# A change to a kernel

A Trainium2 kernel in raw Bass. Each change is traced through the code before it is run; then its result is given, and at the end why.

## The inputs

From the reference program:

~~~python
kernel_name = 'mk_seq_preln_d4_jaxref_r8_244b53'
~~~

The reference program's inputs, by name, type and shape:

~~~text
L0_attn_x: float32 [1, 2048, 128]
L0_attn_W_Q: float32 [16, 64, 128]
L0_attn_b_Q: float32 [16, 64]
L0_attn_W_K: float32 [16, 64, 128]
L0_attn_b_K: float32 [16, 64]
L0_attn_W_V: float32 [16, 64, 128]
L0_attn_b_V: float32 [16, 64]
L0_attn_W_O: float32 [16, 128, 64]
L0_attn_b_O: float32 [128]
L0_ffn_wg: float32 [128, 8]
L0_ffn_W: float32 [8, 128, 128]
L0_ffn_b: float32 [8, 128]
L1_attn_w_q: float32 [128, 1024]
L1_attn_w_k: float32 [128, 1024]
L1_attn_w_v: float32 [128, 1024]
L1_attn_w_u: float32 [1024, 128]
L1_attn_b_u: float32 [128]
L1_ffn_W_r: float32 [128, 128]
L1_ffn_W_k: float32 [128, 128]
L1_ffn_W_v: float32 [128, 128]
L1_ffn_mu_r: float32 [128]
L1_ffn_mu_k: float32 [128]
L2_attn_q_weight: float32 [128, 16, 8]
L2_attn_v_weight: float32 [128, 16, 8]
L2_attn_out_w: float32 [128, 128]
L2_attn_out_b: float32 [128]
L2_ffn_W1: float32 [512, 128]
L2_ffn_b1: float32 [512]
L2_ffn_W2: float32 [128, 512]
L2_ffn_b2: float32 [128]
L3_attn_ext_w1: float32 [5, 128, 64]
L3_attn_ext_b1: float32 [5, 64]
L3_attn_ext_w2: float32 [5, 64]
L3_attn_ext_b2: float32 [5]
L3_attn_qkv_w: float32 [128, 3072]
L3_attn_out_w: float32 [1024, 128]
L3_attn_out_b: float32 [128]
L3_attn_faw: float32 [16, 5]
L3_ffn_w1: float32 [512, 128]
L3_ffn_b1: float32 [512]
L3_ffn_w2: float32 [128, 512]
L3_ffn_b2: float32 [128]
~~~

## The kernel

This version passes the check below. Parts that the changes do not touch are left out, as marked.

~~~python
from contextlib import ExitStack
import numpy as np
import concourse.bass as bass
from concourse import mybir
F32 = mybir.dt.float32
F32R = mybir.dt.float32r
BF16 = mybir.dt.bfloat16
ALU = mybir.AluOpType
ACT = mybir.ActivationFunctionType
AX = mybir.AxisListType
P = 128
T = 2048
D = 128
NT = T // P
CH = 512
NC = T // CH
TPC = CH // P
HEADS, DH = 16, 64
PAIRS = HEADS // 2
QUADS = PAIRS // 2
E_EXP = 8
CAP = T // E_EXP
FF = 512
NJ = FF // P
# ... lines 25 to 31 left out
NF, FH = 5, 64
ROW_M, ROW_B, ROW_R, ROW_C = 0, 2, 4, 11
MAXB, OUT, MISC = 4, 6, 7
RING = 8
def at_least(engine, sem, value):
    if not (isinstance(value, int) and value <= 0):
# ... lines 38 to 45 stand in the diff
        for i in range(1, QUADS - 1):
            stage(i, 0, (True, True, True), main=True, prep=True, tail=True)
            stage(i, 1, (True, True, True), main=True, prep=True, tail=True)
    else:
        with fori(1, QUADS - 1) as i:
            stage(i, 0, (True, True, True), main=True, prep=True, tail=True)
            stage(i, 1, (True, True, True), main=True, prep=True, tail=True)
    stage(QUADS - 1, 0, (True, True, True), main=True, prep=True, tail=True)
    stage(QUADS - 1, 1, (True, True, True), main=True, prep=False, tail=True)
class Layer:
    def __init__(self, n, causal, scale, biased, featured):
        self.n, self.causal, self.scale = n, causal, scale
        self.biased, self.featured = biased, featured
        self.loads = 2 if biased else 1
        self.rows = 4 if featured else 0
        self.steps = []
        for c in range(NC):
            for j in range(0, TPC * (c + 1) if causal else NT, 2):
                two = [(jj, max(jj - TPC * c, 0) * P if causal else 0, causal and jj >= TPC * c) for jj in (j, j + 1)]
# ... lines 65 to 69 left out
        for k, (c, two) in enumerate(self.steps):
# ... lines 71 to 79 left out
        self.base = 0 if causal else 1
        self.units = []
        if featured:
            self.units.append([("tile0",)])
# ... lines 84 to 97 left out
        self.U = len(self.units)
        self.relus_to, self.tops_to = [0], [0]
        for u in self.units:
            plain = u[0][0] == "tile0"
            self.relus_to.append(self.relus_to[-1] + (0 if plain else 1))
            self.tops_to.append(self.tops_to[-1] + (1 if plain else 2 * len(u)))
        self.NR, self.NTOP = self.relus_to[-1], self.tops_to[-1]
        last_at = 8 if causal else 20
        full = [u for u in range(self.U) if self.units[u][0][0] != "tile0"]
        self.unit_at = {u: last_at - (len(full) - 1 - n_) for n_, u in enumerate(full)}
        if featured:
            self.unit_at[0] = self.unit_at[1]
        if causal:
            self.qk = [("Q", 0), ("K", 0), ("Q", 1), ("K", 1), ("K", 2), ("Q", 2), ("Q", 3), ("K", 3)]
            qk_at, v_at = (0, 1, 5, 6, 11, 12, 16, 18), (5, 6, 11, 12)
            mt_at, den_at, v_slot, wait = (-5, -3, 3, 10), (4, 8, 14, 21), 1, 3
        else:
            self.qk = [("K", 0), ("K", 1), ("K", 2), ("K", 3), ("Q", 0), ("Q", 1), ("Q", 2), ("Q", 3)]
            qk_at, v_at = (0, 1, 3, 4, 5, 8, 9, 11), (12, 13, 16, 17)
            mt_at, den_at, v_slot, wait = (-2, 6, 14, 22), (10, 18, 26, 34), 0, 4
        op_at = [k + wait + 1 for k in den_at]
        self.jobs = [(k - self.K, 0, kind, c) for k, (kind, c) in zip(qk_at, self.qk)]
        self.jobs += [(k - self.K, v_slot, "V", c) for c, k in enumerate(v_at)]
# ... lines 121 to 126 stand in the diff
    def here(self, items, k, main, prep, tail):
        found = []
        for item in items:
            for rel, on in ((0, main), (1, prep), (-1, tail)):
                if on and item[0] == k - rel * self.K:
                    found.append((item[1], rel, *item[2:]))
        return sorted(found, key=lambda f: f[0])
# ... lines 134 to 139 stand in the diff
            if found:
                return found[-1]
        return None
    def qk_index(self, kind, c):
        return self.qk.index((kind, c))
    def qk_needed(self, t):
        last = t // TPC if self.causal else NC - 1
        return max([self.qk_index("Q", t // TPC)] + [self.qk_index("K", c) for c in range(last + 1)]) + 1
    def chunk_units(self, c):
        return max(u for u, segs in enumerate(self.units) for g in segs
                   if g[0] == "seg" and g[1] // TPC == c and g[6]) + 1
    def k_needed(self, t):
# ... lines 152 to 157 stand in the diff
            return ctx.enter_context(nc.sbuf_tensor(name, shape, dt))
        def sem(name):
            return ctx.enter_context(nc.semaphore(name))
        x = sb("x", [P, NT, D])
        yT = sb("yT", [P, T + 2])
        Qh = [sb(f"Qh_{p}", [P, T], F32R) for p in range(2)]
        Ql = [sb(f"Ql_{p}", [P, T], F32R) for p in range(2)]
        Kh = [sb(f"Kh_{p}", [P, T], F32R) for p in range(2)]
        Kl = [sb(f"Kl_{p}", [P, T], F32R) for p in range(2)]
        Kd = [sb(f"Kd_{p}", [P, T // 2], F32R) for p in range(2)]
        V = [sb(f"V_{p}", [P, NT, P]) for p in range(2)]
        auxQ = [sb(f"auxQ_{p}", [P, T], BF16) for p in range(2)]
        auxK = sb("auxK", [P, T], BF16)
        work = sb("work", [P, 2 * RING, CH])
# ... lines 172 to 178 stand in the diff
        oN = sb("oN", [P, CH])
        den = sb("den", [P, CH])
        dcomp = sb("dcomp", [16, CH // 8])
        rcomp = sb("rcomp", [16, CH // 8])
        rden = sb("rden", [P, CH])
        wqk = [sb(f"wqk_{p}", [P, 2 * P]) for p in range(2)]
        wv = [sb(f"wv_{p}", [P, P]) for p in range(2)]
        wo = [sb(f"wo_{p}", [P, D]) for p in range(2)]
        bqk = sb("bqk", [P, 2, 2])
        bvT = sb("bvT", [P, PAIRS])
        ident = sb("ident", [P, P])
        masks = sb("masks", [P, 6, P], BF16)
        negb = sb("negb", [P, CH], BF16)
        selq = sb("selq", [P, P], BF16)
        mk0 = sb("mk0", [P, P], BF16)
        before = sb("before", [P, P])
# ... lines 195 to 230 left out
        wo_all = work[:, 12:14, :].rearrange("p a (u d) -> p (a u) d", d=D)
        bv_all = work[:, 14:16, :].rearrange("p a (u d) -> p (a u) d", d=P)
        masks_in = work[:, 0:2, :].rearrange("p a q -> p (a q)")
# ... lines 234 to 239 stand in the diff
        dve_step = sem("dve_step")
        consts_ready = sem("consts_ready")
        bv_ready = sem("bv_ready")
# ... lines 243 to 246 left out
        yt_ready = sem("yt_ready")
# ... lines 248 to 279 left out
        A[2]["bias_in"] = sem("bias_in")
        aux_ready = sem("aux_ready")
        aux_in = sem("aux_in")
        cleared, masks_ready = sem("cleared"), sem("masks_ready")
# ... lines 284 to 319 left out
        def _(sp):
# ... lines 321 to 324 left out
            def attention(L):
                s = A[L.n]
                K = L.K
                def load_pair(h, p):
                    sp.dma_start(wqk[p][:], a[f"wqk_{L.n}"][:, bass.ds(h * 2 * P, 2 * P)]).then_inc(s["wqk_in"], 16)
                    if L.biased:
                        sp.dma_start(bqk[:, p, :], a["L0_bqk"][bass.ds(h * P, P), :]).then_inc(s["wqk_in"], 16)
                    sp.dma_start(wv[p][:], a[f"wv_{L.n}"][:, bass.ds(h * P, P)]).then_inc(s["wv_in"], 16)
                def load_out(h, p):
                    sp.dma_start(wo[p][:], a[wouts[L.n]][bass.ds(h * P, P), :]).then_inc(s["wo_in"], 16)
                def load_bias(h, p):
                    for h2 in range(2):
                        sp.dma_start(bT[p][h2 * TPC:(h2 + 1) * TPC, :, :],
                                     brow_dram[bass.ds(2 * h + h2, 1), :].rearrange("o (c r q) -> (o r) c q", c=NC, r=TPC))\
                            .then_inc(s["bias_in"], 16)
                        sp.dma_start(auxQ[p][h2 * DH + ROW_B:h2 * DH + ROW_B + 2, :],
                                     bparts_dram[bass.ds(2 * h + h2, 1), :, :].rearrange("o m t -> (o m) t"))\
                            .then_inc(s["bias_in"], 16)
                def max_rows(h, c, p):
                    sp.wait_ge(s["mt_ready"], NC * h + c + 1)
                    at_least(sp, s["mrow_done"], 64 * (NC * h + c))
                    for h2 in range(2):
                        for m in range(2):
                            row = h2 * DH + ROW_M + m
                            sp.dma_start(auxQ[p][row:row + 1, c * CH:(c + 1) * CH].rearrange("o (r q) -> o r q", q=P),
                                         mrow[h2 * TPC:(h2 + 1) * TPC, c % 2, m, :]).then_inc(s["mrow_done"], 16)
                def sums_out(h, c):
                    sp.wait_ge(s["den_ready"], NC * h + c + 1)
                    for h2 in range(2):
                        sp.dma_start(dcomp[h2 * 8:(h2 + 1) * 8, :],
                                     den[h2 * DH:h2 * DH + 1, :].rearrange("o (r q) -> o r q", r=8)).then_inc(s["comp_in"], 16)
                def inverse_in(h, c):
                    sp.wait_ge(s["inv_ready"], NC * h + c + 1)
                    sp.dma_start(rden_dram.rearrange("h (r q) -> (h r) q", r=8), rcomp[:]).then_inc(s["inv_out"], 16)
                    sp.wait_ge(s["inv_out"], 16 * (NC * h + c + 1))
                    for h2 in range(2):
                        sp.dma_start(rden[head(h2), :], rden_dram[h2:h2 + 1, :].to_broadcast([DH, CH])).then_inc(s["rden_in"], 16)
                def stage(i, p, prev, main, prep, tail):
                    n = 2 * i + p
                    par = {0: p, 1: 1 - p, -1: 1 - p}
                    loads_next = n + 2 < PAIRS
                    for k in range(K):
                        if k == 0:
                            if main and loads_next:
                                sp.wait_ge(s["wqk_in"], 16 * L.loads * (n + 2))
                                sp.wait_ge(s["wv_in"], 16 * (n + 2))
                                if L.causal:
                                    sp.wait_ge(s["lo_ready"], 8 * n + 8)
# ... lines 373 to 380 stand in the diff
                        if k == 8 and main and prep:
                            at_least(sp, s["op_ready"], NC * n)
                            load_out(n + 1, 1 - p)
                        for _, rel, kind, c in L.here(L.jobs, k, main, prep, tail):
                            if kind == "mt":
                                max_rows(n + rel, c, par[rel])
                            elif kind == "den":
                                sums_out(n + rel, c)
# ... lines 389 to 399 stand in the diff
            sp.wait_ge(A[0]["x_added"], NC * PAIRS)
            attention(LAYERS[1])
            sp.wait_ge(A[1]["x_added"], NC * PAIRS)
            sp.wait_ge(F[0]["f_psum"], NC)
            sp.dma_start(work[:, 8:8 + NC, :].rearrange("p c q -> p (c q)"), a["c_aux"]).then_inc(aux_in, 16)
            for c in range(NC):
                sp.wait_ge(br_ready, c + 1)
                sp.dma_start(brow_dram[:, c * CH:(c + 1) * CH], brow).then_inc(br_out, 16)
                sp.wait_ge(bp_ready, 2 * c + 2)
                sp.dma_start(bparts_dram[:, :, c * CH:(c + 1) * CH], bparts).then_inc(br_out, 16)
            sp.wait_ge(br_out, 32 * NC)
            sp.wait_ge(aux_ready, 1)
            attention(LAYERS[2])
            sp.wait_ge(F[1]["f_used"], NC)
            sp.dma_start(out.rearrange("b (t p) d -> p (b t) d", p=P), x[:]).then_inc(out_done, 16)
            sp.wait_ge(out_done, 16)
        @block.tensor
        def _(pe):
            def layernorm(k):
                for t in range(NT):
                    pe.wait_ge(yn_ready, k * NT + t + 1)
                    mm = pe.transpose(ps[:, t // TPC, (t % TPC) * P:(t % TPC + 1) * P],
                                      work[:, t // TPC, (t % TPC) * P:(t % TPC + 1) * P], ident[:])
                    if t % TPC == TPC - 1:
                        mm.then_inc(yt_psum, 1)
            def attention(L):
                s = A[L.n]
                K, U = L.K, L.U
                def mm(o, w, m, start, stop):
                    return pe.matmul(o, w, m, start=start, stop=stop, skip_group_check=True)
                def released(kind, h, c):
                    if kind in ("Q", "K"):
                        pe.wait_ge(s["lo_ready"], 8 * h + L.qk_index(kind, c) + 1)
                    elif kind == "V":
                        pe.wait_ge(s["v_ready"], NC * h + c + 1)
                    elif kind == "mt":
                        pe.wait_ge(s["mv_ready"], 2 * NC * h + 2 * c + 1)
                    elif kind == "den":
# ... lines 438 to 461 stand in the diff
                            ins = mm(ps[head(h2), MISC, :], ones[:, 0:DH], acc[:, c % 2, h2, :], True, True)
                        ins.then_inc(s["den_psum"], 1)
                    else:
                        if c == 0:
# ... lines 466 to 473 stand in the diff
                    j, q0, diag = tiles[two]
                    at_least(pe, s["p_ready"], 2 * K * n + 2 * k - 1 + two)
                    keys = slice(j * P, (j + 1) * P)
# ... lines 477 to 482 left out
                    if diag:
                        for m in range(2):
                            for h2 in range(2):
# ... lines 486 to 501 stand in the diff
                        odd = L.causal and ends and t % 2 == 0
                        w = (nb - 1 if odd else nb) * P
                        if w:
# ... lines 505 to 542 stand in the diff
                    c, tiles = L.steps[k]
                    if k == L.first[c]:
                        at_least(pe, s["o_ready"], NC * n + c)
# ... lines 546 to 552 left out
                def stage(i, p, prev, main, prep, tail):
# ... lines 554 to 559 left out
                    def jobs(k, slot):
# ... lines 561 to 566 left out
                    for k in range(K):
                        units = L.unit_here(k, main, prep)
# ... lines 569 to 577 left out
                        for u, rel in units:
                            if L.units[u][0][0] == "tile0":
                                if L.featured:
                                    pe.wait_ge(s["bias_in"], 64 * (n + rel) + 64)
# ... lines 582 to 585 left out
                            if L.units[u][0][0] != "tile0":
# ... lines 587 to 590 left out
                        elif tail and k == 0:
                            values(n - 1, 1 - p, K - 1)
                        jobs(k, 1)
# ... lines 594 to 600 stand in the diff
                released(kind, last, c)
                job("den", last, NC - 1, 1)
                released("den", last, NC - 1)
                job("op", last, NC - 1, 1)
            def experts():
                pe.wait_ge(yt_ready, 2 * NC)
                pe.wait_ge(const_in, 16 * N_CONST)
                for t in range(NT):
                    mm = pe.matmul(ps[:, 0, t * E_EXP:(t + 1) * E_EXP], yv[:, t * P:(t + 1) * P], wg[:],
                                   start=True, stop=True)
                mm.then_inc(lg_ready, 1)
# ... lines 612 to 616 left out
                for t in range(NT):
                    pe.transpose(ps[0:E_EXP, 3 + t % 2, 0:P], small[:, 5, t, :], ident[:]).then_inc(cT_psum, 1)
# ... lines 619 to 621 left out
            def expert_tile(t):
                if t >= 2:
                    pe.wait_ge(x_exp, E_EXP * (t - 2) + E_EXP)
                b0 = 6 if t % 2 == 0 else 0
# ... lines 626 to 630 left out
            def channel_mix():
                for c in range(NC):
# ... lines 633 to 636 left out
                    for t in range(TPC):
                        mm = pe.matmul(ps[:, c % 2, t * P:(t + 1) * P],
# ... lines 639 to 645 left out
            def mix_out(c):
                pe.wait_ge(k_ready, c + 1)
                for t in range(TPC):
                    mm = pe.matmul(ps[:, 4 + c, t * P:(t + 1) * P], work[:, 4 + c, t * P:(t + 1) * P], wmix[:, 2, :],
                                   start=True, stop=True)
                mm.then_inc(mo_psum, 1)
            def l2_attention():
# ... lines 653 to 658 left out
                for c in range(NC):
                    pe.wait_ge(yt_ready, 4 * NC + c + 1)
                    for t in range(TPC):
                        mm = pe.matmul(ps[:, c, t * P:(t + 1) * P], yv[:, (c * TPC + t) * P:(c * TPC + t + 1) * P],
# ... lines 663 to 679 left out
            def mlp_out(n, c):
                s = F[n]
                pe.wait_ge(s["h_ready"], NJ * (c + 1))
                for t in range(TPC):
                    for j in range(NJ):
                        mm = pe.matmul(ps[:, 4 + c, t * P:(t + 1) * P], work[:, j * 4 + c, t * P:(t + 1) * P],
                                       wm[:, 2 * n + 1, j * P:(j + 1) * P], start=(j == 0), stop=(j == NJ - 1))
                mm.then_inc(s["f_psum"], 1)
            def weights():
# ... lines 689 to 691 left out
                for m in range(2):
                    for j in range(NJ):
                        mm = pe.transpose(ps[:, 1 + m, j * P:(j + 1) * P], work[:, 4 + m, j * P:(j + 1) * P], ident[:])
                    mm.then_inc(wT_psum, 1)
                pe.wait_ge(bv_ready, 1)
                for u in range(PAIRS):
                    mm = pe.matmul(ps[:, 7, 0:D], bv_all[:, u, :], wo_all[:, u, :], start=(u == 0), stop=(u == PAIRS - 1))
                mm.then_inc(gam_psum, 1)
            def features():
# ... lines 701 to 703 left out
                for c in range(NC):
                    for m in range(3):
                        M = P if m < 2 else FH
# ... lines 707 to 711 left out
                    for m in range(3):
                        M = P if m < 2 else FH
                        mm = pe.matmul(ps[0:NF, 3, :], w2b[0:M, m, :], work[0:M, m, :], start=(m == 0), stop=(m == 2))
                    mm.then_inc(ft_psum, 1)
# ... lines 716 to 720 left out
            pe.wait_ge(const_in, 16 * N_CONST)
            pe.wait_ge(consts_ready, 1)
            weights()
# ... lines 724 to 736 stand in the diff
            layernorm(4)
            l2_attention()
            layernorm(5)
# ... lines 740 to 747 left out
        def _(act):
            def layernorm(k):
                act.wait_ge(var_ready, k + 1)
                act.activation(sd[:], stats[:, :, 0], ACT.Sqrt).then_inc(sd_ready, 1)
                for c in range(NC):
                    act.wait_ge(yt_psum, k * NC + c + 1)
                    act.activation(yv[:, c * CH:(c + 1) * CH], bank(c), ACT.Copy).then_inc(yt_ready, 1)
            def attention(L):
                s = A[L.n]
                K, U = L.K, L.U
                def copy_out(h, c):
                    act.wait_ge(s["pv_done"], K * h + L.end[c])
                    at_least(act, s["on_ready"], NC * h + c - 1)
                    act.activation(oT[:, c % 2, :], bank(OUT), ACT.Copy).then_inc(s["o_ready"], 1)
                def sums(h, c):
# ... lines 763 to 777 stand in the diff
                def stage(i, p, prev, main, prep, tail):
                    n = 2 * i + p
                    par = {0: p, 1: 1 - p, -1: 1 - p}
                    for k in range(K):
                        jobs = L.here(L.jobs, k, main, prep, tail)
                        if main:
                            for two in range(2):
                                q0 = L.steps[k][1][two][1]
                                e = (2 * k + two) % RING
                                act.wait_ge(s["st_ready"], 2 * K * n + 2 * k + two + 1)
                                back = k - RING // 2
                                summed = L.sums_to[back + 1] if back >= 0 else L.sums_to[K + back + 1] - L.NS
                                at_least(act, s["acc_ready"], L.NS * n + summed)
                                at_least(act, s["pv_done"], K * n + back + 1)
                                act.activation(work[:, 2 * e:2 * e + 2, q0:CH], ps[:, 2 * two:2 * two + 2, q0:CH], ACT.Exp,
                                               scale=L.scale).then_inc(s["p_ready"], 1)
                        for sl, rel, kind, c in jobs:
                            if sl == 0:
                                job(kind, n + rel, c, par[rel])
                        for u, rel in L.unit_here(k, main, prep):
                            if L.units[u][0][0] != "tile0":
                                h = n + rel
                                w = L.units[u][-1][2] + L.units[u][-1][4] * P
                                act.wait_ge(s["md_ready"], L.NR * h + L.relus_to[u] + 1)
                                act.activation(over[:, :, 0:w], ps[:, MAXB:MAXB + 2, 0:w], ACT.Relu).then_inc(s["relu_ready"], 1)
                        for sl, rel, kind, c in jobs:
                            if sl == 1:
# ... lines 805 to 811 stand in the diff
            attention(LAYERS[0])
            layernorm(1)
# ... lines 814 to 823 left out
            for c in range(NC):
                act.wait_ge(r_psum, c + 1)
                act.activation(work[:, 8 + c, :], bank(c % 2), ACT.Sigmoid).then_inc(r_ready, 1)
                act.wait_ge(k_psum, c + 1)
                act.activation(work[:, 12 + c, :], bank(2 + c % 2), ACT.Relu).then_inc(kr_ready, 1)
# ... lines 829 to 837 left out
            for c in range(NC):
                for m in range(3):
                    M = P if m < 2 else FH
# ... lines 841 to 843 left out
                    act.activation(work[0:M, m, :], ps[0:M, m, :], ACT.Gelu, bias=bext[0:M, m:m + 1]).then_inc(ft_ready, 1)
# ... lines 845 to 853 left out
            for m in range(NC * NJ):
                act.wait_ge(F[1]["h_psum"], m + 1)
                c, j = m // NJ, m % NJ
                act.activation(work[:, j * 4 + c, :], bank(m % 4), ACT.Gelu, bias=b1[:, 1, j:j + 1]).then_inc(F[1]["h_ready"], 1)
        @block.gpsimd
        def _(pool):
            for p in range(2):
                pool.memset(auxQ[p][:], 0.0)
# ... lines 862 to 867 stand in the diff
                pool.memset(auxK[h2 * DH:h2 * DH + ROW_R, :], 1.0)
                pool.memset(negb[h2 * DH:h2 * DH + 1, :], -BIG)
                pool.memset(selq[h2 * DH:h2 * DH + 1, 0:NREG], 1.0).then_inc(cleared, 1)
            pool.wait_ge(cleared, 3)
        @block.vector
        def _(dve):
# ... lines 874 to 893 left out
                    dve.wait_ge(yn_ready, (k + 1) * NT)
                    link(dve.tensor_tensor(x[:], x[:], obias[:, bias:bias + 1, :].to_broadcast([P, NT, D]), ALU.add))
# ... lines 896 to 915 stand in the diff
                            dve.scalar_tensor_tensor(mval[:], top, -1.0, bT[p][:, c, :], ALU.mult, ALU.subtract)\
                                .then_inc(s["mv_ready"], 1)
                        else:
                            dve.tensor_scalar(mval[:], top, -1.0, None, ALU.mult).then_inc(s["mv_ready"], 1)
# ... lines 920 to 932 left out
                def normalise(h, c):
# ... lines 934 to 936 left out
                    dve.tensor_tensor(oN[:], oT[:, c % 2, :], rden[:], ALU.mult).then_inc(s["on_ready"], 1)
                def add(n, k):
                    c, tiles = L.steps[k]
                    slots = [2 * ((2 * k + two) % RING) for two in range(2)]
                    done = L.NS * n + L.sums_to[k]
                    for m, op in enumerate(L.sums[k]):
                        if op[0] == "pair":
# ... lines 944 to 946 left out
                            dve.tensor_tensor(acc[:, c % 2, :, q0:CH], work[:, slots[0]:slots[0] + 2, q0:CH],
                                              work[:, slots[1]:slots[1] + 2, q0:CH], ALU.add).then_inc(s["acc_ready"], 1)
# ... lines 949 to 951 left out
                        else:
                            _, two, q0 = op
                            o = acc[:, c % 2, :, q0:CH]
# ... lines 955 to 965 stand in the diff
                    for _, t, col, b, nb, begins, ends in L.units[u]:
                        w = nb * P
                        for h2 in range(2):
                            start = LOWEST if begins else mpart[:, 1, h2, t:t + 1]
                            if L.featured and t == 0 and begins:
# ... lines 971 to 977 stand in the diff
                    par = {0: p, 1: 1 - p, -1: 1 - p}
                    for k in range(K):
                        jobs = L.here(L.jobs, k, main, prep, tail)
                        units = L.unit_here(k, main, prep)
                        for u, rel in units:
                            if L.units[u][0][0] == "tile0":
                                tops(n + rel, u)
                        if main:
                            add(n, k)
                        for sl, rel, kind, c in jobs:
                            if sl == 0:
                                job(kind, n + rel, c, par[rel])
                        for _, rel, kind, c in L.here(L.later, k, main, prep, tail):
                            if kind == "inv":
                                inverse(n + rel, c)
                            else:
                                normalise(n + rel, c)
                        for sl, rel, kind, c in jobs:
                            if sl == 1:
                                job(kind, n + rel, c, par[rel])
# ... lines 998 to 1004 stand in the diff
                dve.wait_ge(s["x_added"], NC * PAIRS)
            def abs_sum(o, w):
                return dve.tensor_reduce(o, w, AX.X, ALU.add, apply_absolute_value=True)
# ... lines 1008 to 1155 left out
            dve.tensor_copy(masks[:].rearrange("p m q -> p (m q)"), masks_in[:, 0:6 * P]).then_inc(masks_ready, 1)
            dve.wait_ge(masks_ready, 1)
            dve.tensor_scalar(mu[:, 2:4], mu[:, 0:2], -1.0, 1.0, ALU.mult, ALU.add)
# ... lines 1159 to 1164 stand in the diff
            experts()
            link(dve.memset(bqk[:], 0.0))
            layernorm(2, bias=1)
# ... lines 1168 to 1226 left out
    tiles = lambda w: w.reshape(NJ, P, D).transpose(1, 0, 2).reshape(P, FF)
# ... lines 1228 to 1250 left out
~~~

## The check

Each version is built for the chip and then run in the instruction-level simulator with its race detector on. The run must end, and the outputs must be finite and agree with the reference within bounds. A version can fail by a data race, a semaphore race, a deadlock, NaN or inf, wrong values, a read of memory that it has not written, or a refusal by the build. The simulator fills memory that was never written with NaN and refuses most reads of bytes that still belong to an earlier tile. The race detector takes semaphore waits and drains, with what follows from them, as order. Queue order serves between TensorE's matmuls and transposes, except in the row-tile case below; on another engine it does not order a compute instruction's write after an earlier compute instruction's read, whatever the distance. It also counts as data races, when nothing orders them, two engines on one PSUM bank and 32-partition quadrant, reads included; two matmuls from different row tiles of one tiling mode into one bank and quadrant; and two Pool instructions in which different Q7 cores both read or both write the same 16 partitions, the cores being counted from each operand's start partition. A wait on an engine's compute instruction covers its earlier compute instructions. Most reads of SBUF or PSUM bytes last written under another tensor's name are refused, padding included.

## Change 1, to the kernel above

~~~diff
--- before.py
+++ after.py
@@ -38,8 +38,8 @@
         engine.wait_ge(sem, value)
 def head(h2):
     return slice(h2 * DH, (h2 + 1) * DH)
-def each_stage(fori, stage):
-    stage(-1, 1, (False, False, False), main=False, prep=True, tail=False)
+def each_stage(fori, opening, stage):
+    opening()
     stage(0, 0, (False, True, False), main=True, prep=True, tail=False)
     stage(0, 1, (True, True, False), main=True, prep=True, tail=True)
     if fori is None:
@@ -121,6 +121,25 @@
         self.jobs += [(k, 0, "mt", c) for c, k in enumerate(mt_at)]
         self.jobs += [(k, 0, "den", c) for c, k in enumerate(den_at)]
         self.jobs += [(k, 0, "op", c) for c, k in enumerate(op_at)]
+        early = [u for u in range(self.U) if self.unit_at[u] < 0]
+        mts = [c for c, k in enumerate(mt_at) if k < 0]
+        self.opening, units = [], list(early)
+        ahead = 2 if causal else 5
+        others = self.qk[ahead:] + [("V", c) for c in range(NC)]
+        for kind, c in self.qk[:ahead]:
+            self.opening.append(("job", kind, c))
+        if featured:
+            self.opening.append(("unit", units.pop(0)))
+        while units or others or mts:
+            while mts and (not units or units[0] >= self.chunk_units(mts[0])):
+                self.opening.append(("job", "mt", mts.pop(0)))
+            ready = not others or all(self.qk_needed(g[1]) <= 8 - sum(o[0] != "V" for o in others)
+                                      for u in units[:1] for g in self.units[u])
+            if units and ready:
+                self.opening.append(("unit", units.pop(0)))
+            if others:
+                self.opening.append(("job", *others.pop(0)))
+        self.n_open = len(early)
         self.later = [(k + 1, 1, "inv", c) for c, k in enumerate(den_at)]
         self.later += [(k + wait, 1, "mul", c) for c, k in enumerate(den_at)]
         self.copies = [(k, 2, "out", c) for c, k in enumerate(self.end)]
@@ -134,6 +153,15 @@
     def unit_here(self, k, main, prep):
         return [(u, rel) for u in range(self.U) for rel, on in ((0, main), (1, prep))
                 if on and self.unit_at[u] == k - rel * self.K]
+    def opening_items(self):
+        jobs, units = 0, 0
+        for item in self.opening:
+            if item[0] == "job":
+                yield (*item, jobs % 4)
+                jobs += 1
+            else:
+                yield (*item, None, MAXB + 2 * (units % 2))
+                units += 1
     def last_job(self, main, prep, tail):
         for k in reversed(range(self.K)):
             found = self.here(self.jobs, k, main, prep, tail)
@@ -152,6 +180,7 @@
         return (t // TPC if self.causal else NC - 1) + 1
 LAYERS = [Layer(0, False, 0.125, True, False), Layer(1, True, 1.0 / 64, False, False),
           Layer(2, False, 0.125, False, True)]
+LN_OF = [0, 2, 6]
 def program(nc, a, out):
     with ExitStack() as ctx:
         def sb(name, shape, dt=F32):
@@ -172,7 +201,7 @@
         acc = sb("acc", [P, 2, 2, CH])
         over = sb("over", [P, 2, CH])
         mpart = sb("mpart", [P, 2, 2, NT])
-        mcol = sb("mcol", [P, NC, 2 * TPC])
+        mcol = sb("mcol", [P, NC, DH])
         mval = sb("mval", [2 * TPC, P])
         mrow = sb("mrow", [2 * TPC, 2, 2, P], BF16)
         oT = sb("oT", [P, 2, CH])
@@ -234,6 +263,8 @@
         ps = ctx.enter_context(nc.psum_tensor("ps", [P, 8, CH], F32))
         def bank(b):
             return ps[:, b, :]
+        def excess_of(b):
+            return over if b == MAXB else work[:, 2 * RING - 2:2 * RING, :]
         yv = yT[:, 1:T + 1]
         const_in = sem("const_in")
         x_in = sem("x_in")
@@ -373,8 +404,6 @@
                                 else:
                                     sp.wait_ge(s["v_ready"], NC * n + NC)
                                 load_pair(n + 2, p)
-                            if not main:
-                                load_out(n + 1, 1 - p)
                         if k == 1 and prep and L.featured:
                             at_least(sp, s["st_ready"], 2 * K * n)
                             load_bias(n + 1, 1 - p)
@@ -389,11 +418,18 @@
                         for _, rel, kind, c in L.here(L.later, k, main, prep, tail):
                             if kind == "inv":
                                 inverse_in(n + rel, c)
-                load_pair(0, 0)
-                sp.wait_ge(s["wqk_in"], 16 * L.loads)
-                sp.wait_ge(s["wv_in"], 16)
-                load_pair(1, 1)
-                each_stage(None, stage)
+                def opening():
+                    load_pair(0, 0)
+                    load_out(0, 0)
+                    if L.featured:
+                        load_bias(0, 0)
+                    sp.wait_ge(s["wqk_in"], 16 * L.loads)
+                    sp.wait_ge(s["wv_in"], 16)
+                    load_pair(1, 1)
+                    for what, kind, c, b in L.opening_items():
+                        if what == "job" and kind == "mt":
+                            max_rows(0, c, 0)
+                each_stage(None, opening, stage)
                 sums_out(PAIRS - 1, NC - 1)
                 inverse_in(PAIRS - 1, NC - 1)
             attention(LAYERS[0])
@@ -438,24 +474,26 @@
                         pe.wait_ge(s["den_ready"], NC * h + c + 1)
                     else:
                         pe.wait_ge(s["x_added"], NC * h + c + 1)
-                def job(kind, h, c, p):
+                def job(kind, h, c, p, b=MISC):
                     if kind in ("Q", "K"):
                         if (kind, c) == L.qk[0]:
                             pe.wait_ge(s["wqk_in"], 16 * L.loads * h + 16 * L.loads)
-                        cols = slice(0, P) if kind == "Q" else slice(P, 2 * P)
-                        pe.matmul(bank(MISC), wqk[p][:, cols], yv[:, c * CH:(c + 1) * CH],
-                                  start=True, stop=True).then_inc(s["proj_ready"], 1)
+                        w = 0 if kind == "Q" else P
+                        for h2 in range(2):
+                            ins = mm(ps[head(h2), b, :], wqk[p][:, w + h2 * DH:w + (h2 + 1) * DH],
+                                     yv[:, c * CH:(c + 1) * CH], True, True)
+                        ins.then_inc(s["proj_ready"], 1)
                     elif kind == "V":
                         if c == 0:
                             pe.wait_ge(s["wv_in"], 16 * h + 16)
                         for t in range(TPC):
-                            ins = pe.matmul(ps[:, MISC, t * P:(t + 1) * P],
-                                            yv[:, (c * TPC + t) * P:(c * TPC + t + 1) * P], wv[p][:],
-                                            start=True, stop=True)
+                            for h2 in range(2):
+                                k0 = (c * TPC + t) * P + h2 * DH
+                                ins = mm(ps[head(h2), b, t * P:(t + 1) * P], yv[:, k0:k0 + DH], wv[p][:], True, True)
                         ins.then_inc(s["v_psum"], 1)
                     elif kind == "mt":
                         pe.wait_ge(s["top_ready"], L.NTOP * h + L.tops_to[L.chunk_units(c)])
-                        pe.transpose(ps[0:2 * TPC, MISC, 0:P], mcol[:, c, :], ident[:]).then_inc(s["mt_psum"], 1)
+                        mm(ps[0:DH, b, 0:P], mcol[:, c, :], ident[:], True, True).then_inc(s["mt_psum"], 1)
                     elif kind == "den":
                         pe.wait_ge(s["acc_ready"], L.NS * h + L.sums_to[L.end[c]])
                         for h2 in range(2):
@@ -466,8 +504,9 @@
                             pe.wait_ge(s["wo_in"], 16 * h + 16)
                         pe.wait_ge(s["on_ready"], NC * h + c + 1)
                         for t in range(TPC):
-                            ins = pe.matmul(ps[:, MISC, t * P:(t + 1) * P], oN[:, t * P:(t + 1) * P], wo[p][:],
-                                            start=True, stop=True)
+                            for h2 in range(2):
+                                k0 = t * P + h2 * DH
+                                ins = mm(ps[head(h2), MISC, t * P:(t + 1) * P], oN[:, k0:k0 + DH], wo[p][:], True, True)
                         ins.then_inc(s["op_ready"], 1)
                 def scores(n, p, k, two):
                     c, tiles = L.steps[k]
@@ -486,16 +525,16 @@
                                 ins = mm(ps[:, 2 * two + h2, q0:q0 + P], masks[head(h2), m, :], masks[head(h2), 2 + m, :],
                                          False, m == 1)
                     ins.then_inc(s["st_ready"], 1)
-                def tile0(h, p):
+                def tile0(h, p, b0=MAXB):
                     pe.wait_ge(s["hi_ready"], 8 * h + L.qk_needed(0))
                     at_least(pe, s["top_ready"], L.NTOP * h)
                     for h2 in range(2):
-                        mm(ps[:, MAXB + h2, 0:P], Qh[p][head(h2), 0:P], Kh[p][head(h2), 0:P], True, False)
+                        mm(ps[:, b0 + h2, 0:P], Qh[p][head(h2), 0:P], Kh[p][head(h2), 0:P], True, False)
                     for h2 in range(2):
-                        ins = mm(ps[:, MAXB + h2, 0:P], auxQ[p][head(h2), 0:P], mk0[head(h2), :], False, True)
+                        ins = mm(ps[:, b0 + h2, 0:P], auxQ[p][head(h2), 0:P], mk0[head(h2), :], False, True)
                     ins.then_inc(s["mb_ready"], 1)
-                def excess(h, p, u):
-                    at_least(pe, s["top_ready"], L.NTOP * h + L.tops_to[u])
+                def excess(h, p, u, b0=MAXB, back=0):
+                    at_least(pe, s["top_ready"], L.NTOP * h + L.tops_to[max(u - back, 0)])
                     for _, t, col, b, nb, _, ends in L.units[u]:
                         pe.wait_ge(s["hi_ready"], 8 * h + L.qk_needed(t))
                         pe.wait_ge(s["kd_ready"], NC * h + L.k_needed(t))
@@ -505,38 +544,38 @@
                             masked = L.featured and b == 0
                             diag = L.causal and ends and not odd
                             for h2 in range(2):
-                                ins = mm(ps[:, MAXB + h2, col:col + w], Qh[p][head(h2), t * P:(t + 1) * P],
+                                ins = mm(ps[:, b0 + h2, col:col + w], Qh[p][head(h2), t * P:(t + 1) * P],
                                          Kd[p][head(h2), b * P:b * P + w], True, not (masked or diag or odd))
                             if masked:
                                 for h2 in range(2):
-                                    ins = mm(ps[:, MAXB + h2, col:col + P], auxQ[p][head(h2), t * P:(t + 1) * P],
+                                    ins = mm(ps[:, b0 + h2, col:col + P], auxQ[p][head(h2), t * P:(t + 1) * P],
                                              mk0[head(h2), :], False, True)
                             if diag:
                                 for m in range(2):
                                     for h2 in range(2):
-                                        ins = mm(ps[:, MAXB + h2, col + w - P:col + w], masks[head(h2), m, :],
+                                        ins = mm(ps[:, b0 + h2, col + w - P:col + w], masks[head(h2), m, :],
                                                  masks[head(h2), 4 + m, :], False, m == 1)
                         if odd:
                             for h2 in range(2):
-                                ins = mm(ps[:, MAXB + h2, col + w:col + w + P], auxK[head(h2), 0:P], negb[head(h2), 0:P],
+                                ins = mm(ps[:, b0 + h2, col + w:col + w + P], auxK[head(h2), 0:P], negb[head(h2), 0:P],
                                          w == 0, True)
                     ins.then_inc(s["md_ready"], 1)
-                def base(h, p, u):
+                def base(h, p, u, b0=MAXB):
                     pe.wait_ge(s["relu_ready"], L.NR * h + L.relus_to[u] + 1)
                     for _, t, col, b, nb, _, ends in L.units[u]:
                         odd = L.causal and ends and t % 2 == 0
                         masked = L.featured and t == 0
                         tiles = Kh[p][:].rearrange("p (b two k) -> p b two k", two=2, k=P)
                         for h2 in range(2):
-                            ins = mm(ps[:, MAXB + h2, col:col + nb * P], Qh[p][head(h2), t * P:(t + 1) * P],
+                            ins = mm(ps[:, b0 + h2, col:col + nb * P], Qh[p][head(h2), t * P:(t + 1) * P],
                                      tiles[head(h2), b:b + nb, L.base, :], True, not (masked or odd))
                         if masked:
                             for h2 in range(2):
-                                ins = mm(ps[:, MAXB + h2, col:col + nb * P], selq[head(h2), :], negb[head(h2), 0:nb * P], False, True)
+                                ins = mm(ps[:, b0 + h2, col:col + nb * P], selq[head(h2), :], negb[head(h2), 0:nb * P], False, True)
                         if odd:
                             for m in range(2):
                                 for h2 in range(2):
-                                    ins = mm(ps[:, MAXB + h2, col + (nb - 1) * P:col + nb * P], masks[head(h2), m, :],
+                                    ins = mm(ps[:, b0 + h2, col + (nb - 1) * P:col + nb * P], masks[head(h2), m, :],
                                              masks[head(h2), 4 + m, :], False, m == 1)
                     ins.then_inc(s["mb_ready"], 1)
                 def values(n, p, k):
@@ -594,7 +633,32 @@
                         for u, rel in units:
                             if L.units[u][0][0] != "tile0":
                                 base(n + rel, par[rel], u)
-                each_stage(pe.Fori, stage)
+                def opening():
+                    based = None
+                    for what, kind, c, b in L.opening_items():
+                        if kind == "mt" and based is not None:
+                            base(0, 0, *based)
+                            based = None
+                        if what == "job":
+                            if kind != "mt":
+                                pe.wait_ge(yt_ready, NC * LN_OF[L.n] + max(c, b) + 1)
+                            if job_at[b] is not None:
+                                released(*job_at[b])
+                            job(kind, 0, c, 0, b)
+                            job_at[b] = (kind, 0, c)
+                        elif L.units[kind][0][0] == "tile0":
+                            pe.wait_ge(s["bias_in"], 64)
+                            tile0(0, 0, b)
+                        else:
+                            excess(0, 0, kind, b, 1)
+                        if based is not None:
+                            base(0, 0, *based)
+                        based = (kind, b) if what == "unit" and L.units[kind][0][0] != "tile0" else None
+                    if based is not None:
+                        base(0, 0, *based)
+                    pe.wait_ge(s["v_ready"], NC)
+                job_at = [None] * 4
+                each_stage(pe.Fori, opening, stage)
                 last = PAIRS - 1
                 values(last, 1, K - 1)
                 _, _, kind, c = L.last_job(True, False, True)
@@ -724,13 +788,11 @@
             layernorm(0)
             pe.wait_ge(cleared, 3)
             pe.wait_ge(masks_ready, 1)
-            pe.wait_ge(yt_ready, NC)
             attention(LAYERS[0])
             layernorm(1)
             pe.wait_ge(yt_ready, 2 * NC)
             experts()
             layernorm(2)
-            pe.wait_ge(yt_ready, 3 * NC)
             attention(LAYERS[1])
             layernorm(3)
             channel_mix()
@@ -763,15 +825,15 @@
                     act.wait_ge(s["den_psum"], NC * h + c + 1)
                     at_least(act, s["comp_in"], 32 * (NC * h + c))
                     act.activation(den[:], bank(MISC), ACT.Copy).then_inc(s["den_ready"], 1)
-                def job(kind, h, c, p):
+                def job(kind, h, c, p, b=MISC):
                     if kind in ("Q", "K"):
                         act.wait_ge(s["proj_ready"], 8 * h + L.qk_index(kind, c) + 1)
                         dst, w = (Qh, 0) if kind == "Q" else (Kh, 1)
-                        act.activation(dst[p][:, c * CH:(c + 1) * CH], bank(MISC), ACT.Identity,
+                        act.activation(dst[p][:, c * CH:(c + 1) * CH], bank(b), ACT.Identity,
                                        bias=bqk[:, p, w:w + 1]).then_inc(s["hi_ready"], 1)
                     elif kind == "V":
                         act.wait_ge(s["v_psum"], NC * h + c + 1)
-                        act.activation(V[p][:, c * TPC:(c + 1) * TPC, :].rearrange("p t d -> p (t d)"), bank(MISC),
+                        act.activation(V[p][:, c * TPC:(c + 1) * TPC, :].rearrange("p t d -> p (t d)"), bank(b),
                                        ACT.Copy).then_inc(s["v_ready"], 1)
                     elif kind == "den":
                         sums(h, c)
@@ -805,7 +867,15 @@
                                 job(kind, n + rel, c, par[rel])
                         for _, rel, _, c in L.here(L.copies, k, main, prep, tail):
                             copy_out(n + rel, c)
-                each_stage(act.Fori, stage)
+                def opening():
+                    for what, kind, c, b in L.opening_items():
+                        if what == "job":
+                            job(kind, 0, c, 0, b)
+                        elif L.units[kind][0][0] != "tile0":
+                            w = L.units[kind][-1][2] + L.units[kind][-1][4] * P
+                            act.wait_ge(s["md_ready"], L.relus_to[kind] + 1)
+                            act.activation(excess_of(b)[:, :, 0:w], ps[:, b:b + 2, 0:w], ACT.Relu).then_inc(s["relu_ready"], 1)
+                each_stage(act.Fori, opening, stage)
                 copy_out(PAIRS - 1, NC - 1)
                 sums(PAIRS - 1, NC - 1)
             layernorm(0)
@@ -862,6 +932,7 @@
             pool.memset(auxK[:], 0.0)
             pool.memset(negb[:], 0.0)
             pool.memset(selq[:], 0.0)
+            pool.memset(mcol[:], 0.0)
             pool.memset(mk0[:], 0.0).then_inc(cleared, 1)
             pool.wait_ge(cleared, 1)
             for h2 in range(2):
@@ -896,20 +967,20 @@
             def attention(L):
                 s = A[L.n]
                 K, U = L.K, L.U
-                def job(kind, h, c, p):
+                def job(kind, h, c, p, b=MISC):
                     cols = slice(c * CH, (c + 1) * CH)
                     if kind in ("Q", "K"):
                         dve.wait_ge(s["hi_ready"], 8 * h + L.qk_index(kind, c) + 1)
                         hi, lo, w = (Qh[p], Ql[p], 0) if kind == "Q" else (Kh[p], Kl[p], 1)
-                        dve.scalar_tensor_tensor(lo[:, cols], bank(MISC), bqk[:, p, w:w + 1], hi[:, cols].bitcast(F32),
+                        dve.scalar_tensor_tensor(lo[:, cols], bank(b), bqk[:, p, w:w + 1], hi[:, cols].bitcast(F32),
                                                  ALU.add, ALU.subtract).then_inc(s["lo_ready"], 1)
                         if kind == "K":
-                            tiles = Kh[p][:].bitcast(F32).rearrange("p (b two k) -> p b two k", two=2, k=P)
-                            dve.tensor_tensor(Kd[p][:, c * (CH // 2):(c + 1) * (CH // 2)].rearrange("p (b k) -> p b k", k=P),
+                            tiles = Kh[p][:].bitcast(F32).rearrange("p (n two k) -> p n two k", two=2, k=P)
+                            dve.tensor_tensor(Kd[p][:, c * (CH // 2):(c + 1) * (CH // 2)].rearrange("p (n k) -> p n k", k=P),
                                               tiles[:, 2 * c:2 * c + 2, 1 - L.base, :], tiles[:, 2 * c:2 * c + 2, L.base, :],
                                               ALU.subtract).then_inc(s["kd_ready"], 1)
                     elif kind == "mt":
-                        top = ps[0:2 * TPC, MISC, 0:P]
+                        top = ps[0:2 * TPC, b, 0:P]
                         dve.wait_ge(s["mt_psum"], NC * h + c + 1)
                         if L.featured:
                             dve.wait_ge(s["bias_in"], 64 * h + 64)
@@ -955,11 +1026,12 @@
                             dve.wait_ge(s["p_ready"], 2 * K * n + 2 * k + two + 1)
                             dve.wait_ge(s["acc_ready"], done + m)
                             dve.tensor_tensor(o, o, work[:, slots[two]:slots[two] + 2, q0:CH], ALU.add).then_inc(s["acc_ready"], 1)
-                def tops(h, u):
+                def tops(h, u, b0=MAXB):
                     based = U * h + u + 1
+                    clipped = excess_of(b0)
                     if L.units[u][0][0] == "tile0":
                         dve.wait_ge(s["mb_ready"], based)
-                        dve.tensor_reduce(mpart[:, 0, :, 0], ps[:, MAXB:MAXB + 2, 0:P], AX.X, ALU.max).then_inc(s["top_ready"], 1)
+                        dve.tensor_reduce(mpart[:, 0, :, 0], ps[:, b0:b0 + 2, 0:P], AX.X, ALU.max).then_inc(s["top_ready"], 1)
                         return
                     at_least(dve, s["top_ready"], L.NTOP * h + L.tops_to[u])
                     dve.wait_ge(s["mb_ready"], based)
@@ -971,7 +1043,7 @@
                                 start = mpart[:, 0, h2, t:t + 1]
                             to = h2 * TPC + t % TPC
                             dst = mcol[:, t // TPC, to:to + 1] if ends else mpart[:, 1, h2, t:t + 1]
-                            dve.tensor_tensor_reduce(over[:, h2, col:col + w], ps[:, MAXB + h2, col:col + w], over[:, h2, col:col + w],
+                            dve.tensor_tensor_reduce(clipped[:, h2, col:col + w], ps[:, b0 + h2, col:col + w], clipped[:, h2, col:col + w],
                                                      1.0, start, ALU.add, ALU.max, dst).then_inc(s["top_ready"], 1)
                 def stage(i, p, prev, main, prep, tail):
                     n = 2 * i + p
@@ -998,7 +1070,13 @@
                         for u, rel in units:
                             if L.units[u][0][0] != "tile0":
                                 tops(n + rel, u)
-                each_stage(None, stage)
+                def opening():
+                    for what, kind, c, b in L.opening_items():
+                        if what == "job":
+                            job(kind, 0, c, 0, b)
+                        else:
+                            tops(0, kind, b)
+                each_stage(None, opening, stage)
                 inverse(PAIRS - 1, NC - 1)
                 normalise(PAIRS - 1, NC - 1)
                 job("op", PAIRS - 1, NC - 1, 1)
@@ -1159,6 +1237,7 @@
             for m in range(3):
                 dve.tensor_scalar(w2b[:, m, :], w2m[:, m, :], w2ext[:, m:m + 1], None, ALU.mult)
             dve.wait_ge(x_in, 16)
+            dve.wait_ge(cleared, 3)
             layernorm(0, bias=0)
             attention(LAYERS[0])
             layernorm(1)
~~~

### Trace

**Step 1. The diff in order.**
- `each_stage` takes `opening` in place of `stage(-1, 1, ...)`.
- `Layer` builds `self.opening`. `opening_items` gives jobs banks 0-3 and units banks 4/5 or 6/7.
- `LN_OF = [0, 2, 6]`. `mcol` grows from 8 to 64 columns per chunk. `excess_of(6)` is `work[:, 14:16]`.
- SP: the opening loads pair 0, `wo`, bias and pair 1, then does `max_rows`.
- PE: Q/K/V/op split into two 64-column halves, mt becomes a matmul, and units take `b0` and `back`. The opening replaces the `yt_ready` waits of layers 0 and 1.
- ACT and DVE: `job` takes `b`, `tops` takes `b0`.
- Pool clears `mcol`; DVE waits `cleared` 3.

**Step 2. Are the split matmuls right?** V writes `ps[head(h2), b, t*P...]` from `yv[:, k0:k0+DH]` with `k0 = (c*TPC+t)*P + h2*DH`. Partition h2·64+i therefore holds token k0+i, as before. `op` has the same form, and Q/K split the weight columns. Contraction is over all 128 rows, so no two row tiles arise. Each `start=True` clears bits only, and no group stays open, so cleared bits cost nothing; the Trainium skill says first_mm clears bits, not data, over bank × written quadrants. Outputs start at partition 0 or 64, legal column tiles.

**Step 3. Does mt read unwritten columns?** `mcol[:, c, :]` is [128, 64] and DVE fills 8 columns. Pool's memset precedes the `mk0` memset that increments `cleared`. DVE waits `cleared` 3 before `layernorm(0)` and PE before `attention(LAYERS[0])`. The increments are 1 + 2 = 3, and Pool waits on nothing but itself. Rows 0-7 of the product are the transpose. Growth is 4·56·4 = 896 bytes; the full total cannot be formed.

**Step 4. The causal order by hand.** Pairs per t are t//2+1. Up to four per unit, with a new unit at each chunk, gives 20 units at −11..8, so units 0-10 are early (the unit builder is left out). List: Q0 b0, K0 b1, u0, Q1 b2, u1, K1 b3, mt0 b0, u2, K2 b1, u3, Q2 b2, u4, Q3 b3, u5, K3 b0, mt1 b1, u6, V0 b2, u7, V1 b3, u8, V2 b0, u9, V3 b1, u10. u2 needs Q1 and K1 (`qk_needed` 4), and 8−4 = 4 lets it in. Each reuse calls `released`: mt0 waits for Q0's lo, V3 for mt1's `mv_ready`. The four last jobs are V, and `pe.wait_ge(s["v_ready"], NC)` frees banks 0-3 for scores.

**Step 5. Non-causal order.** There are 32 units at −11..20, so 11 are early. K0-K3 and Q0 take b0,1,2,3,0; then u0 Q1(b1), u1 Q2(b2), u2 Q3(b3), u3 V0(b0), u4 V1, u5 V2, u6 V3(b3), u7, mt0(b0), u8, u9, u10. mt0 is the last user of bank 0, and no later job releases it. May scores overwrite it under DVE's read? `excess(10, back=1)` waits `tops_to[9]`, which includes u8's tops. DVE reads mt0 before u8, so that wait covers it. With features the unit numbers shift by one, and u11 waits through u9, again after mt0.

**Step 6. Unit banks.** u uses the bank pair of u−2, and `tops_to[max(u - back, 0)]` covers units up to u−2. `over` or `work[14:16]` is rewritten by ACT only after `md_ready`, which follows that wait. `base` waits `relu_ready`, and DVE waits `mb_ready`. ACT and DVE never meet on a bank.

**Step 7. Can the opening deadlock?** A unit's base is issued after the next item, or before it if that item is mt. Between excess and base, a job may wait for a job four places back. In causal order Q2 waits for Q1, which DVE meets after u0; base u0 was issued just after Q1. For mt1, base u5 has gone out after K3. In non-causal order u10 needs tops u8, and base u8 followed excess u9. SP supplies bias and weights before its mt waits. No cycle appears.

**Step 8. Is yv ready, and are the layernorm banks free?** `max(c, b) + 1` covers both the copy of chunk c and ACT's read of bank b. For layer 2 the features' banks 0-3 matter as well. The first job waits `wqk_in`, whose DMA SP issues after `br_out` and `aux_ready`, so those readers are ordered too.

**Step 9. `work[14:16]`.** In layer 0 it holds `bv_all`, read by PE in `weights()` before any excess; ACT's `md_ready` covers that. Exp first writes those slots at k=3, two=1, with no `acc_ready` or `pv_done` wait. The main excess at k=0 waits for all opening tops before later scores, and `st_ready` carries that to ACT.

**Step 10. Handing over banks 6 and 7.** u9 (featured u11) may still be read by DVE in banks 6/7 when `stage(0, 0)` begins. At k=0 a head-1 projection goes into MISC = 7. Its release covers an mt or K3, not u9's tops. What orders it? Excess of the unit at step 0 (u11; u12 featured) waits `tops_to[u]`, with `back=0`, so every opening top. The place of slot 0's `jobs` relative to excess is left out (569-577, 582-585, 587-590). The four lines 587-590 hold excess and the `if` with its values call; one more line fits a `jobs(k, 0)` before `values`. If it stands before excess, bank 7 races. The printed lines show no such order, so no fault is established. Values in bank 6 come after excess.

**Step 11. auxQ and loads.** `max_rows(0, 0, 0)` writes columns 0-511 of auxQ after mt0, so after every chunk-0 unit's read; later units read columns from 512. `load_bias(1, 1)` comes after SP's `mt_ready` wait, by which DVE has passed `bias_in` 64. In `opening_items`, units yield `c=None`, and `max(c, b)` is reached only for jobs.

**Step 12. Weighing.** No certain fault was found. The riskiest new access is u9's tops in banks 6/7 against the first MISC job. The line that closes it is `at_least(pe, s["top_ready"], L.NTOP * h + L.tops_to[max(u - back, 0)])` at k=0, provided excess precedes slot 0's jobs. The forecast is a pass, with a data race on bank 7 as the main alternative.

Verdict before the run: it passes the check (chance of passing: 66 in 100).

### Result

The version failed with a data race.

~~~text
RaceCondition: Single-core race (core 0)
WRITE(wv_0) without proper synchronization with prior op READ(wv_0) which is PE instruction #7175, but this WRITE is only synchronized with PE instructions through #7127. The current op is SDMA packets on HWDGE queue of SP (qSPDynamicHW) engines 0,1,2,3,4,5,6,7,8,9,10,11,12,13,14,15 (#363 on engine 0).
Prior Instruction I-9468 :  PE Matmult out=[dt.float32@ps_set+262528:[[4096, 64], [1, 128]]] in=[dt.float32@wv_0_set:[[128, 128], [1, 128]], dt.float32@yT_set+1473:[[2050, 128], [1, 64]]] start_tensor_calc=True stop_tensor_calc=True tile_size=(128, 64) tile_position=(0, 64)  update:S[v_psum_1]++1
Current Instruction I-610 :  SP DMACopy out=[dt.float32@wv_0_set:[[128, 128], [1, 128]]] in=[dt.float32@in_wv_1_set+256:[[1024, 128], [1, 128]]] queue=qSPDynamicHW mode=Copy oob_is_err=True cce_op=AluOpType.bypass single_packet=False ant_dge_precooked=True  update:S[wv_in_1]+=16
~~~

## Trying a fix

The write is SP's `load_pair(2, 0)` in layer 1, issued at k=0 of `stage(0, 0)`; the read is the last matmul of V2. Its column start 1473 is 1 + 11·128 + 64, so c=2, t=3, h2=1. Before that load the causal branch waits only for `lo_ready` 8·n+8. The stage order puts V at steps 5, 6, 11, 12 and K3 at 18, so K3's low part used to cover every V job. The new opening puts `self.qk[ahead:]` before the four V items in `others`, so V0 to V3 follow K3. PE #7127 is likely K3's projection; V2 and V3 lie behind it. The repair has to order the load after V3 too, while `lo_ready` stays for later heads. Taking `v_ready` out of the `else` does so without reordering the opening. The non-causal branch already waits for `v_ready`, and V is last there.

~~~diff
--- before.py
+++ after.py
@@ -402,6 +402,5 @@
                                 if L.causal:
                                     sp.wait_ge(s["lo_ready"], 8 * n + 8)
-                                else:
-                                    sp.wait_ge(s["v_ready"], NC * n + NC)
+                                sp.wait_ge(s["v_ready"], NC * n + NC)
                                 load_pair(n + 2, p)
                         if k == 1 and prep and L.featured:
~~~

ACT raises `v_ready` only after `v_psum`, which follows the last V matmul, so a count of 4 at n=0 orders all reads of `wv_0` before the load. For later heads V still finishes in the preceding stage, so the wait adds no cycle. Layers 0 and 2 keep the same order. The remaining risk lies in what the message hid: the hand-over of banks 6 and 7 in the causal layer, and the featured opening of layer 2. Chance of passing: 80 in 100.

The patched version passed the check.

The pass confirms that `wv_0` is now reloaded only after pair 0's V reads, and it showed no fault at the bank hand-over or in the featured opening; the patched version was not run on a chip. The fix section's guess that PE #7127 is K3's projection is wrong: SP's `max_rows(0, 1, 0)` in the opening waits for `mt_ready` 2, and so for mt1's matmul, which PE issues after K3. That wait does not cover the V jobs either, since all four come after mt1. The patch cures the fault. It gives up only the too-early reload: for later heads K3 follows the V jobs, so the added wait orders nothing new. The printed lines show no other place to mend.

## Why change 1 failed

The rule is in the check: the race detector takes semaphore waits, with what follows from them, as order. A count orders only what precedes the increment that completes it. Before the change the eighth `lo_ready` of a causal pair came after all its V matmuls in PE order, so one wait guarded `wqk` and `wv` together.

A chip can be harmed: engines are independent and unsynchronised access is a real hazard, as the Trainium skill's architecture page states. New weights could reach head pair 0's V (not run).

The trace in hindsight. No step visited the `load_pair(n + 2, p)` guard in SP's `stage`. Step 11, "auxQ and loads", checked of SP's transfers only `max_rows` and `load_bias`. Step 4 had already written the order "K3 b0, mt1 b1, u6, V0 b2", yet it tested only the banks and the handing over against it, never the weights those jobs read.

The silent assumption was that `sp.wait_ge(s["lo_ready"], 8 * n + 8)` still meant that every reader of the pair's weights was done. The lists `qk_at` and `v_at`, and the diff's context lines around `load_pair(n + 2, p)`, are printed, so the fault could be found by reading.

Step 12's "No certain fault was found" therefore missed one. The bank 7 worry of step 10 is unchanged by the repair, and the patched version passed the check with those lines as they were, so the check found no fault there.

To carry over. When a change reorders jobs on a queue, list every wait that uses one job's semaphore as a stand-in for another job, such as a guard on reloading a weight buffer, and recheck that the signalling job still comes after every job that it stands for, or wait for those jobs too.
